# A change to a kernel

A Trainium2 kernel in Tile. Each change is traced through the code before it is run; then its result is given, and at the end why.

## The inputs

From the reference program:

~~~python
kernel_name = 'mk_gnn_preln_d1_gnn_r8_ca77dd'
_drawn_inputs = setup_inputs
def setup_inputs(seed: int=0):
    np.random.seed(seed)
    _w = jnp.asarray
    def _rec_inputs():
        import jax
        import jax.numpy as jnp
        _gk = jax.random.key(seed)
        x = -0.000202 + 1 * jax.random.normal(jax.random.fold_in(_gk, 1), (6250, 128), jnp.float32)
        src = jax.random.randint(jax.random.fold_in(_gk, 2), (200000,), 0, 6250, jnp.int32)
        dst = jnp.minimum((6250 * jax.random.uniform(jax.random.fold_in(_gk, 3), (200000,)) ** 2.0).astype(jnp.int32), 49999)
        _o = jnp.argsort(dst, stable=True)
        src = src[_o]
        dst = dst[_o]
        edge_attr_20 = jax.random.uniform(jax.random.fold_in(_gk, 11), (200000, 20), jnp.float32, 0.0, 1)
        edge_weight1 = jax.random.uniform(jax.random.fold_in(_gk, 13), (200000, 1), jnp.float32, 0.0, 1)
        return (x, src, dst, edge_attr_20, edge_weight1)
    x, src, dst, edge_attr_20, edge_weight1 = _rec_inputs()
    def _L0_gnn_setup():
        import jax, jax.numpy as jnp
        import numpy as np
        N_ATOMS = 6250
        N_PAIRS = 200000
        F = 128
        NF = 128
        RBF = 20
        LOG2 = float(np.log(2.0))
        def shifted_softplus(x):
            return jax.nn.softplus(x) - LOG2
        key = jax.random.key(seed)
        ks = jax.random.split(key, 12)
        inv = lambda n: 1.0 / np.sqrt(n)
        return {'atomic_embedding': jax.random.normal(ks[0], (N_ATOMS, F), jnp.float32), 'pair_indices': jax.random.randint(ks[1], (2, N_PAIRS), 0, N_ATOMS, jnp.int32), 'f_ij': jax.random.uniform(ks[2], (N_PAIRS, RBF), jnp.float32), 'f_ij_cutoff': jax.random.uniform(ks[3], (N_PAIRS, 1), jnp.float32), 'W_in': jax.random.normal(ks[4], (F, NF), jnp.float32) * inv(F), 'W_f1': jax.random.normal(ks[5], (RBF, NF), jnp.float32) * inv(RBF), 'b_f1': jnp.zeros((NF,), jnp.float32), 'W_f2': jax.random.normal(ks[6], (NF, NF), jnp.float32) * inv(NF), 'b_f2': jnp.zeros((NF,), jnp.float32), 'W_o1': jax.random.normal(ks[7], (NF, F), jnp.float32) * inv(NF), 'b_o1': jnp.zeros((F,), jnp.float32), 'W_o2': jax.random.normal(ks[8], (F, F), jnp.float32) * inv(F), 'b_o2': jnp.zeros((F,), jnp.float32)}
    _L0_gnn_all = _L0_gnn_setup()
    _L0_gnn_in = {k: v for k, v in _L0_gnn_all.items() if k in ('W_in', 'W_f1', 'b_f1', 'W_f2', 'b_f2', 'W_o1', 'b_o1', 'W_o2', 'b_o2')}
    del _L0_gnn_all
    return {'x': x, 'src': src, 'dst': dst, 'edge_attr_20': edge_attr_20, 'edge_weight1': edge_weight1, 'L0_gnn_W_in': _L0_gnn_in['W_in'], 'L0_gnn_W_f1': _L0_gnn_in['W_f1'], 'L0_gnn_b_f1': _L0_gnn_in['b_f1'], 'L0_gnn_W_f2': _L0_gnn_in['W_f2'], 'L0_gnn_b_f2': _L0_gnn_in['b_f2'], 'L0_gnn_W_o1': _L0_gnn_in['W_o1'], 'L0_gnn_b_o1': _L0_gnn_in['b_o1'], 'L0_gnn_W_o2': _L0_gnn_in['W_o2'], 'L0_gnn_b_o2': _L0_gnn_in['b_o2']}
def setup_inputs(seed=0):
    import zlib
    import numpy as np
    out = dict(_drawn_inputs(seed))
    spreads = {'L0_gnn_b_f1': (0.0, 0.1),
     'L0_gnn_b_f2': (0.0, 0.1),
     'L0_gnn_b_o1': (0.0, 0.1),
     'L0_gnn_b_o2': (0.0, 0.1)}
    factors = {}
    for name, (base, spread) in spreads.items():
        noise = np.random.default_rng([zlib.crc32(name.encode()), seed]).standard_normal(out[name].shape)
        drawn = base * np.exp(spread * noise) if base else spread * noise
        out[name] = jnp.asarray(drawn.astype(out[name].dtype))
    for name, factor in factors.items():
        out[name] = (out[name] * factor).astype(out[name].dtype)
    return out
~~~

## The kernel

This version passes the check below.

~~~python
from contextlib import ExitStack
import concourse.bass as bass
import concourse.tile as tile
from concourse import mybir
from concourse._compat import with_exitstack
F32 = mybir.dt.float32
BF16 = mybir.dt.bfloat16
I32 = mybir.dt.int32
I16 = mybir.dt.int16
F16 = mybir.dt.float16
AF = mybir.ActivationFunctionType
ALU = mybir.AluOpType
AX = mybir.AxisListType
PSUM = bass.MemoryType.PSUM
DRAM = bass.MemoryType.DRAM
SP = mybir.EngineType.SP
EPS = 1e-5
P = 128
SC = 1024
SEG = 512
DENSE_RATE = 2.2
PREP_GAP = 18
WIN = 42
NR = 3 * WIN
NACC = 4
EARLY_N = 256
@with_exitstack
def tile_gnn(ctx: ExitStack, tc: tile.TileContext, x, fB, cT, srcT, srcr, dstr, win_, wf1, wf2, bias, bo1c, wo1,
             wo2, consts, ident, out, n_edges):
    nc = tc.nc
    N = out.shape[0]
    NP = x.shape[0]
    NB, RB, BE = fB.shape
    EP = NB * BE
    KF = 6 * RB
    K1 = KF + 3
    FE = RB * BE // P
    NSC = EP // SC
    HALF = NSC // 2
    NCH = -(-n_edges // P)
    NQ = -(-NCH // 4)
    NPT = NP // P
    groups = node_groups(NP)
    tgroups = [(g * 512, min(4, (NP - g * 512) // P)) for g in range(-(-NP // 512))]
    NG = len(groups)
    caps = base_caps(NP, NSC)
    ACC_R = NP + P
    ZR = 10 if ACC_R % 10 == 0 else 1
    K1_END, K2_END, K3_END = 0, 8, 64
    Z2, Z3 = (0, 0, 1, 1, 1), (4, 6, 8, 10, 11)
    CE = min(128, EP // P)
    spread = big(NSC)
    rounds, dense_units = dense_plan(NQ, NCH, NP, NG) if spread else ([], {})
    dense_slot = {q: (k, j) for k, qs in enumerate(rounds) for j, q in enumerate(qs)}
    order = {}
    for q in range(NQ):
        if q not in dense_slot:
            for c in range(min(4, NCH - 4 * q)):
                order[4 * q + c] = len(order)
    RET = max(120, len(order) - 48)
    cp = ctx.enter_context(tc.tile_pool(name="cp", bufs=1))
    dp = ctx.enter_context(tc.tile_pool(name="dp", bufs=1, space=DRAM))
    ld = ctx.enter_context(tc.tile_pool(name="ld", bufs=3))
    wk = ctx.enter_context(tc.tile_pool(name="wk", bufs=2))
    sp_ = ctx.enter_context(tc.tile_pool(name="sp", bufs=4))
    ps = ctx.enter_context(tc.tile_pool(name="ps", bufs=2, space=PSUM))
    accs = []
    for k in range(NACC):
        a_ = dp.tile([ACC_R, P], F32, name=f"acc{k}")
        accs.append(a_)
    tab = dp.tile([NP * 3, P], BF16, name="tab")
    reld = dp.tile([NSC, SC], BF16, name="reld")
    src16 = dp.tile([NSC, SC], I16, name="src16")
    fsd = dp.tile([NB, 6, RB * BE], BF16, name="fsd")
    con = cp.tile([P, 16], F32, name="con")
    loads = {}
    st = {}
    fst = {}
    idt = cp.tile([P, P], F32, name="idt")
    x_sb = cp.tile([P, NPT, P], F32, name="x_sb")
    win_sb = cp.tile([P, P], F32, name="win_sb")
    w1f = cp.tile([K1, P], F32, name="w1f")
    w2 = cp.tile([P, P], F32, name="w2")
    bf = cp.tile([3, P], F32, name="bf")
    bo2b = cp.tile([P, P], F32, name="bo2b")
    bo1_sb = cp.tile([P, 1], F32, name="bo1_sb")
    srcT_sb = cp.tile([P, EP // P], I32, name="srcT_sb")
    cT_sb = cp.tile([P, EP // P], F32, name="cT_sb")
    wo1_sb = cp.tile([P, P], F32, name="wo1_sb")
    wo2_sb = cp.tile([P, P], F32, name="wo2_sb")
    accT = cp.tile([P, NP], F32, name="accT")
    zero = accT[:, :ACC_R // ZR] if ZR > 1 else cp.tile([P, ACC_R], F32, name="zero")
    iot = cp.tile([P, 512], F16, name="iot")
    rowid = con[:, 0:1]
    wgt = con[:, 1:2]
    wgt2 = con[:, 2:3]
    trash = con[:, 3:4]
    half = con[:, 4:5]
    def zero_piece(eng, k, j, parts=1):
        v = accs[k].rearrange("(p t) f -> p (t f)", p=P).rearrange("p (r e) -> r p e", r=ZR)
        w = ACC_R // ZR // parts
        for h in range(parts):
            eng.dma_start(v[j][:, h * w:(h + 1) * w], zero[:, :w])
    def xt_load(g):
        o, T = groups[g]
        nc.sync.dma_start(x_sb[:, o // P:o // P + T], x[o:o + T * P, :].rearrange("(t p) f -> p t f", p=P))
    pst = {}
    def prep_stat(g):
        o, T = groups[g]
        bn = wk.tile([P, 4, 6], F32, tag="bn", name="bn", bufs=1)
        mv = wk.tile([P, 4, 2], F32, tag="mv", name="mv", bufs=1)
        for t in range(T):
            nc.vector.bn_stats(bn[:, t], x_sb[:, o // P + t])
        for t in range(T):
            nc.vector.bn_aggr(mv[:, t], bn[:, t])
        var = wk.tile([P, 4], F32, tag="var", name="var", bufs=1)
        nc.vector.tensor_scalar(var[:, :T], mv[:, :T, 1], EPS, None, op0=ALU.add)
        pst[g] = {"mv": mv, "var": var}
    def prep_rs0(g):
        T = groups[g][1]
        r0 = wk.tile([P, 4], F32, tag="r0", name="r0", bufs=1)
        nc.scalar.activation(r0[:, :T], pst[g]["var"][:, :T], AF.Ln)
        nc.scalar.activation(r0[:, :T], r0[:, :T], AF.Exp, scale=-0.5)
        pst[g]["r0"] = r0
    def prep_norm(g):
        o, T = groups[g]
        rs = wk.tile([P, 4], F32, tag="rs", name="rs", bufs=1)
        r0 = pst[g]["r0"]
        nc.vector.tensor_tensor(rs[:, :T], r0[:, :T], r0[:, :T], op=ALU.mult)
        nc.vector.tensor_tensor(rs[:, :T], rs[:, :T], pst[g]["var"][:, :T], op=ALU.mult)
        nc.vector.tensor_scalar(rs[:, :T], rs[:, :T], -0.5, 1.5, op0=ALU.mult, op1=ALU.add)
        nc.vector.tensor_tensor(rs[:, :T], rs[:, :T], r0[:, :T], op=ALU.mult)
        xn = wk.tile([P, 4, P], F32, tag="rm", name="xn", bufs=1)
        for t in range(T):
            nc.vector.tensor_scalar(xn[:, t], x_sb[:, o // P + t], pst[g]["mv"][:, t, 0:1], rs[:, t:t + 1],
                                    op0=ALU.subtract, op1=ALU.mult)
        pst[g]["xn"] = xn
    def prep_tp(g):
        T = groups[g][1]
        hps = ps.tile([P, 4, P], F32, tag="W", name="hps")
        for t in range(T):
            nc.tensor.transpose(hps[:, t, :], pst[g]["xn"][:, t, :], idt)
        pst[g]["hps"] = hps
    def prep_relu(g):
        T = groups[g][1]
        h = wk.tile([P, 4, P], F32, tag="h", name="h", bufs=1)
        nc.scalar.activation(h[:, :T], pst[g]["hps"][:, :T], AF.Relu)
        pst[g]["h"] = h
    def prep_mm(g):
        T = groups[g][1]
        xps = ps.tile([P, 4, P], F32, tag="W", name="xps")
        for t in range(T):
            nc.tensor.matmul(xps[:, t, :], pst[g]["h"][:, t, :], win_sb, start=True, stop=True)
        pst[g]["xs"] = xps
    def prep_x1(g):
        T = groups[g][1]
        x3 = wk.tile([P, 4, 3, P], BF16, tag="x3", name="x3", bufs=1)
        nc.scalar.copy(x3[:, :T, 0], pst[g]["xs"][:, :T])
        pst[g]["x3"] = x3
    def prep_rm(g):
        T = groups[g][1]
        rm = wk.tile([P, 4, P], F32, tag="rm", name="rm", bufs=1)
        nc.vector.tensor_tensor(rm[:, :T], pst[g]["xs"][:, :T], pst[g]["x3"][:, :T, 0], op=ALU.subtract)
        pst[g]["rm"] = rm
    def prep_x2(g):
        T = groups[g][1]
        nc.scalar.copy(pst[g]["x3"][:, :T, 1], pst[g]["rm"][:, :T])
    def prep_x3(g):
        o, T = groups[g]
        w = T * P
        x3 = pst[g]["x3"]
        nc.vector.tensor_tensor(x3[:, :T, 2], pst[g]["rm"][:, :T], x3[:, :T, 1], op=ALU.subtract)
        tab_write(g)
    def tab_write(g):
        o, T = groups[g]
        nc.sync.dma_start(tab[o * 3:(o + T * P) * 3, :].rearrange("(t p k) f -> p t k f", t=T, k=3),
                          pst[g]["x3"][:, :T])
        del pst[g]
    def fb_load(b):
        t_ = ld.tile([P, FE], F32, tag="fb", name="fb", bufs=2)
        nc.sync.dma_start(t_, fB[b].rearrange("r e -> (r e)").rearrange("(p e) -> p e", p=P))
        fst[b] = {"f": t_}
    def fb_1(b):
        f3 = wk.tile([P, 3, FE], BF16, tag="f3", name="f3", bufs=2)
        nc.scalar.copy(f3[:, 0], fst[b]["f"])
        fst[b]["f3"] = f3
    def fb_2(b):
        fr = wk.tile([P, FE], F32, tag="fr", name="fr", bufs=1)
        nc.vector.tensor_tensor(fr, fst[b]["f"], fst[b]["f3"][:, 0], op=ALU.subtract)
        fst[b]["fr"] = fr
    def fb_3(b):
        nc.scalar.copy(fst[b]["f3"][:, 1], fst[b]["fr"])
    def fb_4(b):
        f3 = fst[b]["f3"]
        nc.vector.tensor_tensor(f3[:, 2], fst[b]["fr"], f3[:, 1], op=ALU.subtract)
        v = fsd[b].rearrange("g (p e) -> p g e", p=P)
        nc.sync.dma_start(v[:, 0:3], f3[:, 0:1].to_broadcast([P, 3, FE]))
        nc.sync.dma_start(v[:, 3:5], f3[:, 1:2].to_broadcast([P, 2, FE]))
        nc.sync.dma_start(v[:, 5:6], f3[:, 2:3])
        del fst[b]
    def load_sc(s):
        n = min(SC, NQ * SEG - s * SC)
        pp, hh, nh = s % HALF, s // HALF, n // SEG
        top = caps[s]
        ft = fts[s % len(fts)]
        b, o = s * SC // BE, s * SC % BE
        nc.sync.dma_start(ft[:KF, :n], fsd[b].rearrange("g (r e) -> (g r) e", r=RB)[:, o:o + n])
        sb = ld.tile([P, SC], I16, tag="sb", name="sb")
        nc.sync.dma_start(sb[:, :n], src16[s:s + 1, :n].to_broadcast([P, n]))
        rb = ld.tile([NR, SC], BF16, tag="rb", name="rb")
        nc.sync.dma_start(rb[:, :n], reld[s:s + 1, :n].to_broadcast([NR, n]))
        wn = ld.tile([NR, 2, P], BF16, tag="wn", name="wn")
        _, regs = nc.values_load_multi_w_load_instructions(
            base_i[pp:pp + 1, hh, 0:nh], engines=[SP], min_val=0, max_val=top,
            skip_runtime_bounds_check_because="clamped on the chip to [0, top]")
        for j in range(nh):
            nc.sync.dma_start(wn[:, j, :], tab[bass.ds(regs[j] * 3, NR), :])
        loads[s] = (ft, sb, rb, wn)
    def s1_pe(q):
        ft = loads[q // 2][0]
        j = q % 2
        z = ps.tile([P, 512], F32, tag="z", name="z")
        nc.tensor.matmul(z, ws, ft[:K1, j * SEG:(j + 1) * SEG], start=True, stop=True)
        st[q] = {"z": z}
    def s1_exp(q):
        e = wk.tile([P, 512], F32, tag="e", name="e")
        nc.scalar.activation(e, st[q]["z"], AF.Abs)
        nc.scalar.activation(e, e, AF.Exp, scale=-1.0)
        st[q]["e"] = e
    def s1_ln(q):
        l = wk.tile([P, 512], F32, tag="l", name="l")
        nc.scalar.activation(l, st[q]["e"], AF.Ln, bias=half, scale=0.5)
        st[q]["l"] = l
    def s1_oh(q):
        rb = loads[q // 2][2]
        j = q % 2
        oh = wk.tile([NR, 512], BF16, tag="oh", name="oh")
        nc.vector.tensor_scalar(oh, rb[:, j * SEG:(j + 1) * SEG], rowid[:NR], None, op0=ALU.is_equal)
        st[q]["oh"] = oh
    def s1_eq(q):
        if q in dense_slot:
            return
        sb = loads[q // 2][1]
        j = q % 2
        eq = wk.tile([P, 4, P], F32, tag="eq", name="eq", bufs=3)
        nc.vector.tensor_tensor(eq, sb[:, j * SEG:(j + 1) * SEG].rearrange("p (c i) -> p c i", c=4),
                                srcT_sb[:, q * 4:q * 4 + 4].unsqueeze(2).to_broadcast([P, 4, P]), op=ALU.is_equal)
        st[q]["eq"] = eq
    def s1_guard(q):
        a = wk.tile([P, 512], F32, tag="a", name="a")
        nc.vector.scalar_tensor_tensor(a, st[q]["z"], 0.0, st[q]["l"], op0=ALU.max, op1=ALU.add)
        st[q]["a"] = a
    def nchunks(q):
        return min(4, NCH - 4 * q)
    def s2_pe_x(q):
        wn = loads[q // 2][3]
        j = q % 2
        xg = ps.tile([P, 4, P], F32, tag="xg", name="xg", bufs=1)
        for c in range(4):
            nc.tensor.matmul(xg[:, c, :], st[q]["oh"][:, c * P:(c + 1) * P], wn[:, j, :], start=True, stop=True)
        st[q]["xg"] = xg
    def s2_pe_w(q):
        W = ps.tile([P, 4, P], F32, tag="W", name="W")
        nc.tensor.matmul(W.rearrange("p c f -> p (c f)"), ones3[:, :P], b2rep.rearrange("k c f -> k (c f)"),
                         start=True, stop=False)
        for c in range(4):
            nc.tensor.matmul(W[:, c, :], st[q]["a"][:, c * P:(c + 1) * P], w2, start=False, stop=(c == 3))
        st[q]["W"] = W
    def s2_copy(q):
        xc = wk.tile([P, 4, P], F32, tag="xc", name="xc")
        for c in range(4):
            nc.scalar.mul(xc[:, c, :], st[q]["xg"][:, c, :], cT_sb[:, 4 * q + c:4 * q + c + 1])
        st[q]["xc"] = xc
    def s2_m(q):
        m = ms[q % 3]
        nc.vector.tensor_tensor(m[:, :, :P], st[q]["W"], st[q]["xc"], op=ALU.mult)
        st[q]["m"] = m
    def s3_pe(q):
        if q in dense_slot:
            return
        m = st[q]["m"]
        st[q]["p"] = []
        for h in range(2):
            pp = ps.tile([P, 2, 256], F32, tag="P", name="pp")
            for c in range(2):
                k = 2 * h + c
                nc.tensor.matmul(pp[:, c, :129], st[q]["eq"][:, k, :], m[:, k, :129], start=True, stop=True)
            st[q]["p"].append(pp)
    def s3_copy(q, h):
        if q in dense_slot:
            if h == 0:
                s4_part(q, 0)
            return
        if h == 0:
            st[q]["s"] = sp_.tile([P, 4, 132], F32, tag="s", name="s")
        nc.scalar.copy(st[q]["s"][:, 2 * h:2 * h + 2, :129], st[q]["p"][h][:, :, :129])
    def s3_idx(q):
        if q in dense_slot:
            s4_rem(q, 1)
            return
        s = st[q]["s"]
        jf = sp_.tile([P, 4], F32, tag="jf", name="jf")
        if late.get("jg") != q // 8:
            late["jg"] = q // 8
            late["jd"] = sp_.tile([P, 32], F32, tag="jd", name="jd", bufs=2)
            q8 = q // 8 * 32
            n8 = min(32, EP // P - q8)
            nc.vector.tensor_scalar(late["jd"][:, :n8], srcT_sb[:, q8:q8 + n8], trash, None, op0=ALU.subtract)
        jd = late["jd"][:, 4 * (q % 8):4 * (q % 8) + 4]
        ji = sp_.tile([P, 4], I32, tag="ji", name="ji")
        nc.vector.scalar_tensor_tensor(jf, s[:, :, 128], wgt2, jd, op0=ALU.is_lt, op1=ALU.mult)
        nc.vector.tensor_scalar(ji, jf, trash, None, op0=ALU.add)
        st[q]["ji"] = ji
    def acc_of(k):
        if k < K1_END:
            return 0
        if k < K2_END:
            return k % 2
        if k < K3_END:
            return k % 3
        if k < RET:
            return k % 4
        return 1 + k % 3
    def s4_part(q, k):
        r_, j = dense_slot[q]
        if j == 0 and k == 0:
            parts[r_] = wk.tile([P, 8, 3, P], BF16, tag="parts", name="parts")
            sfs[r_] = wk.tile([P, 8], F32, tag="sf", name="sf")
        src_ = st[q]["m"][:, :, :P] if k == 0 else st[q]["rem"]
        nc.scalar.copy(parts[r_][:, 4 * j:4 * j + 4, k], src_)
    def s4_rem(q, k):
        r_, j = dense_slot[q]
        pt = parts[r_][:, 4 * j:4 * j + 4]
        if k == 1:
            rem = wk.tile([P, 4, P], F32, tag="rem", name="rem", bufs=1)
            nc.vector.tensor_tensor(rem, st[q]["m"][:, :, :P], pt[:, :, 0], op=ALU.subtract)
            nc.vector.tensor_copy(sfs[r_][:, 4 * j:4 * j + 4], srcT_sb[:, 4 * q:4 * q + 4])
            st[q]["rem"] = rem
        else:
            nc.vector.tensor_tensor(pt[:, :, 2], st[q]["rem"], pt[:, :, 1], op=ALU.subtract)
            del st[q]
    def unit_oh(u):
        r_, b, d = u
        w = min(512, NP - b * 512)
        oh = wk.tile([P, 512], BF16, tag="doh", name="doh", bufs=6)
        nc.vector.tensor_scalar(oh[:, :w], iot[:, :w], float(512 * b), sfs[r_][:, d:d + 1], op0=ALU.add,
                                op1=ALU.is_equal)
        dst_[u] = oh
    def unit_mm(u):
        r_, b, d = u
        w = min(512, NP - b * 512)
        if d == 0:
            dst_["dn"] = ps.tile([P, 512], F32, tag="dn", name="dn", bufs=1)
        oh = dst_.pop(u)
        for k in range(3):
            nc.tensor.matmul(dst_["dn"][:, :w], parts[r_][:, d, k], oh[:, :w], start=(d == 0 and k == 0),
                             stop=(d == 7 and k == 2))
    def unit_evac(r_, b):
        w = min(512, NP - b * 512)
        v = accT[:, b * 512:b * 512 + w]
        nc.vector.tensor_tensor(v, dst_.pop("dn")[:, :w], v, op=ALU.add)
    parts, sfs, dst_ = {}, {}, {}
    def s3_scatter(q):
        if q in dense_slot:
            return
        for c in range(nchunks(q)):
            nc.gpsimd.indirect_dma_start(
                out=accs[acc_of(order[4 * q + c])][:, :],
                out_offset=bass.IndirectOffsetOnAxis(ap=st[q]["ji"][:, c:c + 1], axis=0), in_=st[q]["s"][:, c, :P],
                in_offset=None, compute_op=ALU.add)
        del st[q]
    idx = {}
    late = {}
    def load_idx(s):
        dst_sb = wk.tile([HALF, SC], I32, tag="parts", name="dst_sb")
        nc.sync.dma_start(dst_sb, dstr[s * HALF:(s + 1) * HALF])
        src_i = wk.tile([HALF, SC], I32, tag="parts", name="src_i")
        nc.sync.dma_start(src_i, srcr[s * HALF:(s + 1) * HALF])
        idx[s] = (dst_sb, src_i)
    def src_cast(s):
        s16 = wk.tile([HALF, SC], I16, tag="s16", name="s16", bufs=1)
        nc.vector.tensor_copy(s16, idx[s][1])
        nc.sync.dma_start(src16[s * HALF:(s + 1) * HALF, :], s16)
    with tc.manual_schedule():
        nc.scalar.preload_act_table_set("natural_log_exp_and_others")
        nc.gpsimd.memset(zero, 0.0)
        fb_load(0)
        xt_load(0)
        nc.scalar.dma_start(con, consts)
        nc.sync.dma_start(idt, ident)
        load_idx(0)
        nc.sync.dma_start(win_sb, win_)
        nc.sync.dma_start(w1f, wf1)
        nc.sync.dma_start(srcT_sb[:, :CE], srcT[:, :CE])
        nc.sync.dma_start(w2, wf2)
        nc.sync.dma_start(bf, bias[0:1, :].to_broadcast([3, P]))
        nc.sync.dma_start(cT_sb[:, :CE], cT[:, :CE])
        for j in range(ZR):
            zero_piece(nc.gpsimd, 0, j)
        for j in range(ZR):
            zero_piece(nc.gpsimd, 1, j, 2)
        base_i = cp.tile([HALF, 2, 2], I32, name="base_i")
        ext = cp.tile([HALF, 4], F32, name="ext")
        onesc = cp.tile([P, 1], F32, name="onesc")
        ones3 = cp.tile([3, 512], BF16, name="ones3")
        nc.vector.memset(onesc, 1.0)
        fts = []
        for i in range(3):
            ft_ = cp.tile([P, SC], BF16, name=f"ft{i}")
            fts.append(ft_)
        def split3(dst, src, rows, c0, tag):
            p = cp.tile([rows, 3, P], BF16, name=f"{tag}_parts")
            r = cp.tile([rows, P], F32, name=f"{tag}_rem")
            nc.vector.tensor_copy(p[:, 0], src)
            nc.vector.tensor_tensor(r, src, p[:, 0], op=ALU.subtract)
            nc.vector.tensor_copy(p[:, 1], r)
            nc.vector.tensor_tensor(p[:, 2], r, p[:, 1], op=ALU.subtract)
            nc.vector.tensor_scalar(dst, p[:, 0], con[:rows, c0:c0 + 1], None, op0=ALU.mult)
            for k in range(1, 3):
                nc.vector.scalar_tensor_tensor(dst, p[:, k], con[:rows, c0 + k:c0 + k + 1], dst, op0=ALU.mult,
                                               op1=ALU.add)
        def rel(s):
            dst_sb = idx[s][0]
            nc.vector.tensor_scalar(base_i[:, s, :], dst_sb[:, ::SEG], con[:HALF, 5 + s:6 + s], 0.0, op0=ALU.min,
                                    op1=ALU.max)
            rel_f = wk.tile([HALF, SC], F32, tag="rel_f", name="rel_f", bufs=1)
            nc.vector.tensor_tensor(
                rel_f.rearrange("p (h e) -> p h e", h=2), dst_sb.rearrange("p (h e) -> p h e", h=2),
                base_i[:, s, :].unsqueeze(2).to_broadcast([HALF, 2, SEG]), op=ALU.subtract)
            rel_b = wk.tile([HALF, SC], BF16, tag="rel_b", name="rel_b", bufs=1)
            nc.vector.tensor_scalar(rel_b, rel_f, 255.0, None, op0=ALU.min)
            nc.sync.dma_start(reld[s * HALF:(s + 1) * HALF, :], rel_b)
            return rel_f
        def rel_ext(s, rel_f):
            nc.vector.tensor_reduce(ext[:, s:s + 1], rel_f, axis=AX.X, op=ALU.max)
            nc.vector.tensor_reduce(ext[:, 2 + s:3 + s], rel_f, axis=AX.X, op=ALU.min)
        if NB > 1:
            fb_load(1)
        fb_1(0)
        prep_stat(0)
        prep_rs0(0)
        fb_2(0)
        prep_norm(0)
        prep_tp(0)
        fb_3(0)
        prep_relu(0)
        prep_mm(0)
        fb_4(0)
        rel0 = rel(0)
        prep_x1(0)
        src_cast(0)
        prep_rm(0)
        prep_x2(0)
        ws = cp.tile([K1, P], BF16, name="ws")
        split3(ws, w1f, K1, 7, "w1")
        prep_x3(0)
        nc.vector.memset(fts[0][96:P, :], 1.0)
        load_sc(0)
        nc.vector.memset(ones3, 1.0)
        b2p = cp.tile([3, P], BF16, name="b2p")
        split3(b2p, bf, 3, 10, "b2")
        b2rep = cp.tile([3, 4, P], BF16, name="b2rep")
        nc.vector.tensor_copy(b2rep, b2p.unsqueeze(1).to_broadcast([3, 4, P]))
        ms = []
        for i in range(3):
            m_ = cp.tile([P, 4, 132], F32, name=f"m{i}")
            nc.vector.tensor_copy(m_[:, :, 128:129], wgt.unsqueeze(1).to_broadcast([P, 4, 1]))
            ms.append(m_)
        nc.vector.memset(fts[1][96:P, :], 1.0)
        nc.vector.memset(fts[2][96:P, :], 1.0)
        if NQ > 2:
            load_sc(1)
        hooks = {}
        def at(i, point, fn, *a):
            hooks.setdefault((i, point), []).append((fn, a))
        def run(i, point):
            for fn, a in hooks.pop((i, point), []):
                fn(*a)
        def late_cols():
            nc.sync.dma_start(srcT_sb[:, CE:], srcT[:, CE:])
            nc.sync.dma_start(cT_sb[:, CE:], cT[:, CE:])
        if spread:
            at(3, "D2", rel_ext, 0, rel0)
        else:
            rel_ext(0, rel0)
        if CE < EP // P:
            at(20, "L", late_cols)
        def second_half():
            r = rel(1)
            src_cast(1)
            rel_ext(1, r)
        if spread:
            at(12, "L", load_idx, 1)
            at(14, "D2", second_half)
        else:
            load_idx(1)
            second_half()
        for j in range(ZR):
            at(Z2[j // 2] if spread else 0, "L", zero_piece, nc.sync, 2, j)
        for j in range(ZR):
            at(Z3[j // 2] if spread else 0, "L", zero_piece, nc.sync, 3, j)
        for g in range(1, NG):
            if not spread:
                xt_load(g)
                for fn in (prep_stat, prep_rs0, prep_norm, prep_tp, prep_relu, prep_mm, prep_x1, prep_rm, prep_x2,
                           prep_x3):
                    fn(g)
                continue
            t0 = prep_start(g)
            at(t0 - 3, "L", xt_load, g)
            at(t0 - 1, "D2", prep_stat, g)
            at(t0, "A1", prep_rs0, g)
            at(t0, "D2", prep_norm, g)
            at(t0 + 1, "PE2", prep_tp, g)
            at(t0 + 2, "A1", prep_relu, g)
            at(t0 + 2, "PE2", prep_mm, g)
            at(t0 + 3, "A1", prep_x1, g)
            at(t0 + 3, "D1", prep_rm, g)
            at(t0 + 3, "A2", prep_x2, g)
            at(t0 + 3, "D2", prep_x3, g)
        for b in range(1, NB):
            t0 = max(1, 8 * b - 12)
            if b > 1:
                at(max(0, t0 - 3), "L", fb_load, b)
            at(t0, "A1", fb_1, b)
            at(t0, "D2", fb_2, b)
            at(t0 + 1, "A1", fb_3, b)
            at(t0 + 1, "D2", fb_4, b)
        mid = NQ // 2 if spread else 0
        nc.vector.memset(accT[:, ACC_R // ZR:] if ZR > 1 else accT, 0.0)
        nc.gpsimd.iota(iot, pattern=[[1, 512]], base=0, channel_multiplier=0, allow_small_or_imprecise_dtypes=True)
        def late_loads():
            nc.sync.dma_start(bo2b, bias[1:2, :].to_broadcast([P, P]))
            nc.sync.dma_start(bo1_sb, bo1c)
            nc.sync.dma_start(wo1_sb, wo1)
            nc.sync.dma_start(wo2_sb, wo2)
        def r0_load(g):
            o, T = tgroups[g]
            t_ = ld.tile([P, 4, P], F32, tag="f3", name="r0t", bufs=2)
            nc.sync.dma_start(t_[:, :T], accs[0][o:o + T * P, :].rearrange("(t p) f -> p t f", p=P))
            pst["r", g] = t_
        def r0_tp(g):
            T = tgroups[g][1]
            tp = ps.tile([P, 4, P], F32, tag="dn", name="rtp", bufs=1)
            for t in range(T):
                nc.tensor.transpose(tp[:, t, :], pst["r", g][:, t, :], idt)
            pst["p", g] = tp
        def r0_add(g):
            o, T = tgroups[g]
            v = accT[:, o:o + T * P]
            nc.vector.tensor_tensor(v, pst["p", g].rearrange("p t f -> p (t f)")[:, :T * P], v, op=ALU.add)
        def x_bias(t):
            n = min(4, NPT - t)
            v = x_sb[:, t:t + n]
            nc.vector.tensor_tensor(v, v, bo2b.unsqueeze(1).to_broadcast([P, n, P]),
                                    op=ALU.add)
        at(mid, "L", late_loads)
        for t in range(0, NPT, 4):
            i = mid + 8 * (t // 4) if spread else 0
            at(min(i + 4, NQ + 1), "D2", x_bias, t)
        for g in range(len(tgroups)):
            i = NQ - (len(order) - RET) // 4 + 3 + g // 2 if spread else NQ + 2
            at(min(i, NQ + 2), "L", r0_load, g)
            at(min(i + 2, NQ + 3), "PE2", r0_tp, g)
            at(min(i + 3, NQ + 4), "D1", r0_add, g)
        for q in dense_slot:
            at(q + 3, "A1", s4_part, q, 1)
            at(q + 3, "D1", s4_rem, q, 2)
        for i, us in dense_units.items():
            for u in us:
                at(i - 1, "D1", unit_oh, u)
                at(i, "PE2", unit_mm, u)
                if u[2] == 7:
                    at(i + 1, "D0", unit_evac, u[0], u[1])
        for i in range(NQ + 5):
            if i % 2 == 0 and i // 2 + 2 <= (NQ - 1) // 2:
                load_sc(i // 2 + 2)
            run(i, "L")
            run(i, "D0")
            if i < NQ:
                s1_pe(i)
                s1_exp(i)
                s1_ln(i)
                s1_oh(i)
                s1_eq(i)
            run(i, "A1")
            run(i, "D1")
            if 0 <= i - 1 < NQ:
                s2_pe_x(i - 1)
                s2_pe_w(i - 1)
                s2_copy(i - 1)
            if i < NQ:
                s1_guard(i)
            if 0 <= i - 1 < NQ:
                s2_m(i - 1)
            if 0 <= i - 2 < NQ:
                s3_pe(i - 2)
                s3_copy(i - 2, 0)
                s3_copy(i - 2, 1)
            run(i, "PE2")
            run(i, "A2")
            if 0 <= i - 2 < NQ:
                s3_idx(i - 2)
            run(i, "D2")
            if 0 <= i - 2 < NQ:
                s3_scatter(i - 2)
        assert not hooks, hooks.keys()
    flagf = cp.tile([HALF, 4], F32, name="flagf")
    nc.vector.tensor_scalar(flagf[:, 0:2], ext[:, 0:2], float(WIN), None, op0=ALU.is_ge)
    nc.vector.tensor_scalar(flagf[:, 2:4], ext[:, 2:4], 0.0, None, op0=ALU.is_lt)
    fps = ps.tile([1, 4], F32, tag="xg", name="fps", bufs=1)
    nc.tensor.matmul(fps, onesc[:HALF], flagf, start=True, stop=True)
    flag1 = cp.tile([1, 1], F32, name="flag1")
    nc.vector.tensor_reduce(flag1, fps, axis=AX.X, op=ALU.max)
    flagi = cp.tile([1, 1], I32, name="flagi")
    nc.vector.tensor_scalar(flagi, flag1, 0.0, float(NCH), op0=ALU.is_gt, op1=ALU.mult)
    trips = nc.values_load(flagi, min_val=0, max_val=NCH, skip_runtime_bounds_check_because="0 or the number of chunks")
    with tc.For_i(0, trips, 1) as ci:
        dcol = wk.tile([P, 1], I32, bufs=1, tag="dcol", name="dcol")
        nc.sync.dma_start(dcol, dstr.rearrange("s (e o) -> (s e) o", o=1)[bass.ds(ci * P, P), :])
        rcol = wk.tile([P, 1], BF16, bufs=1, tag="rcol", name="rcol")
        nc.sync.dma_start(rcol, reld.rearrange("s (e o) -> (s e) o", o=1)[bass.ds(ci * P, P), :])
        scol = wk.tile([P, 1], I32, bufs=1, tag="scol", name="scol")
        nc.sync.dma_start(scol, srcr.rearrange("s (e o) -> (s e) o", o=1)[bass.ds(ci * P, P), :])
        ccol = wk.tile([P, 1], F32, bufs=1, tag="ccol", name="ccol")
        nc.sync.dma_start(ccol, cT[:, bass.ds(ci, 1)])
        sb = wk.tile([P, P], I32, bufs=1, tag="fsb", name="fsb")
        nc.sync.dma_start(sb, srcr.rearrange("s e -> (s e)")[bass.ds(ci * P, P)].unsqueeze(0).to_broadcast([P, P]))
        ft = wk.tile([P, P], BF16, bufs=1, tag="fft", name="fft")
        nc.vector.memset(ft[96:P, :], 1.0)
        fsel = fsd.rearrange("b g (r e) -> b (g r) e", r=RB)
        nc.sync.dma_start(ft[:KF, :], fsel[bass.ds(ci // (BE // P), 1), :, bass.ds((ci % (BE // P)) * P, P)]
                          .rearrange("o m e -> (o m) e"))
        x3 = wk.tile([P, 3, P], BF16, bufs=1, tag="fx3", name="fx3")
        nc.gpsimd.indirect_dma_start(out=x3.rearrange("p k f -> p (k f)"), out_offset=None,
                                     in_=tab.rearrange("(n k) f -> n (k f)", k=3),
                                     in_offset=bass.IndirectOffsetOnAxis(ap=dcol[:, 0:1], axis=0))
        ok = wk.tile([P, 4], F32, bufs=1, tag="ok", name="ok")
        nc.vector.tensor_scalar(ok[:, 0:1], rcol, float(WIN), None, op0=ALU.is_ge)
        nc.vector.tensor_scalar(ok[:, 1:2], rcol, 0.0, None, op0=ALU.is_lt)
        nc.vector.tensor_tensor(ok[:, 2:3], ok[:, 0:1], ok[:, 1:2], op=ALU.add)
        nc.vector.tensor_tensor(ok[:, 3:4], ok[:, 2:3], ccol, op=ALU.mult)
        xw = wk.tile([P, P], F32, bufs=1, tag="fxw", name="fxw")
        nc.vector.tensor_tensor(xw, x3[:, 0], x3[:, 1], op=ALU.add)
        nc.vector.tensor_tensor(xw, xw, x3[:, 2], op=ALU.add)
        z = ps.tile([P, P], F32, tag="z", name="fz")
        nc.tensor.matmul(z, ws, ft[:K1, :], start=True, stop=True)
        e = wk.tile([P, P], F32, bufs=1, tag="fe", name="fe")
        nc.scalar.activation(e, z, AF.Abs)
        nc.scalar.activation(e, e, AF.Exp, scale=-1.0)
        nc.scalar.activation(e, e, AF.Ln, bias=half, scale=0.5)
        a = wk.tile([P, P], F32, bufs=1, tag="fa", name="fa")
        nc.vector.scalar_tensor_tensor(a, z, 0.0, e, op0=ALU.max, op1=ALU.add)
        W = ps.tile([P, P], F32, tag="W", name="fW")
        nc.tensor.matmul(W, ones3[:, :P], b2rep[:, 0, :], start=True, stop=False)
        nc.tensor.matmul(W, a, w2, start=False, stop=True)
        m = wk.tile([P, 132], F32, bufs=1, tag="fm", name="fm")
        nc.vector.tensor_copy(m[:, 128:129], wgt)
        nc.vector.scalar_tensor_tensor(m[:, :P], W, ok[:, 3:4], xw, op0=ALU.mult, op1=ALU.mult)
        eq = wk.tile([P, P], F32, bufs=1, tag="feq", name="feq")
        nc.vector.tensor_tensor(eq, sb, scol.to_broadcast([P, P]), op=ALU.is_equal)
        pp = ps.tile([P, 132], F32, tag="P", name="fpp")
        nc.tensor.matmul(pp[:, :129], eq, m[:, :129], start=True, stop=True)
        s = wk.tile([P, P], F32, bufs=1, tag="fs", name="fs")
        nc.scalar.copy(s, pp[:, :P])
        dlt = wk.tile([P, 2], F32, bufs=1, tag="dlt", name="dlt")
        nc.vector.tensor_scalar(dlt[:, 0:1], scol, trash, None, op0=ALU.subtract)
        nc.vector.scalar_tensor_tensor(dlt[:, 1:2], pp[:, 128:129], wgt2, dlt[:, 0:1], op0=ALU.is_lt, op1=ALU.mult)
        ji = wk.tile([P, 1], I32, bufs=1, tag="fji", name="fji")
        nc.vector.tensor_scalar(ji, dlt[:, 1:2], trash, None, op0=ALU.add)
        nc.gpsimd.indirect_dma_start(out=accs[1][:, :], out_offset=bass.IndirectOffsetOnAxis(ap=ji[:, 0:1], axis=0),
                                     in_=s, in_offset=None, compute_op=ALU.add)
    with tc.manual_schedule():
        tl = {}
        def t_load(g):
            o, T = tgroups[g]
            al = []
            for k in range(1, NACC):
                t_ = ld.tile([P, 4, P], F32, tag=("sb", "rb", "fb")[k - 1], name=f"a{k}", bufs=(3, 3, 2)[k - 1])
                nc.sync.dma_start(t_[:, :T], accs[k][o:o + T * P, :].rearrange("(t p) f -> p t f", p=P))
                al.append(t_)
            tl[g] = {"a": al}
        def t_sum1(g):
            o, T = tgroups[g]
            a1, a2, a3 = tl[g]["a"]
            nc.gpsimd.tensor_tensor(a2[:, :T], a2[:, :T], a3[:, :T], op=ALU.add)
        def t_sum2(g):
            T = tgroups[g][1]
            a1, a2, _ = tl[g]["a"]
            nc.vector.tensor_tensor(a1[:, :T], a1[:, :T], a2[:, :T], op=ALU.add)
        def t_tp(g):
            T = tgroups[g][1]
            tp = ps.tile([P, 4, P], F32, tag="P", name="tp")
            for t in range(T):
                nc.tensor.transpose(tp[:, t, :], tl[g]["a"][0][:, t, :], idt)
            tl[g]["tp"] = tp
        def t_cp(g):
            w = tgroups[g][1] * P
            o = tgroups[g][0]
            oT = wk.tile([P, 512], F32, tag="xc", name="oT")
            nc.vector.tensor_tensor(oT[:, :w], tl[g]["tp"].rearrange("p t f -> p (t f)")[:, :w], accT[:, o:o + w],
                                    op=ALU.add)
            tl[g]["oT"] = oT
        def t_z(g):
            w = tgroups[g][1] * P
            z = ps.tile([P, 512], F32, tag="z", name="tz")
            nc.tensor.matmul(z[:, :w], wo1_sb, tl[g]["oT"][:, :w], start=True, stop=True)
            e = wk.tile([P, 512], F32, tag="e", name="te")
            nc.scalar.activation(e[:, :w], z[:, :w], AF.Abs, bias=bo1_sb)
            r = wk.tile([P, 512], F32, tag="eq", name="tr", bufs=3)
            nc.scalar.activation(r[:, :w], z[:, :w], AF.Relu, bias=bo1_sb)
            tl[g].update(r=r, e=e)
        def t_ln(g):
            w = tgroups[g][1] * P
            e = tl[g]["e"]
            nc.scalar.activation(e[:, :w], e[:, :w], AF.Exp, scale=-1.0)
            l = wk.tile([P, 512], F32, tag="l", name="tl")
            nc.scalar.activation(l[:, :w], e[:, :w], AF.Ln, bias=half, scale=0.5)
            tl[g]["l"] = l
        def t_act(g):
            w = tgroups[g][1] * P
            a = wk.tile([P, 512], F32, tag="a", name="ta")
            nc.vector.tensor_tensor(a[:, :w], tl[g]["r"][:, :w], tl[g]["l"][:, :w], op=ALU.add)
            tl[g]["act"] = a
        def t_y(g):
            W = ps.tile([P, 4, P], F32, tag="W", name="tW")
            for t in range(tgroups[g][1]):
                nc.tensor.matmul(W[:, t, :], tl[g]["act"][:, t * P:(t + 1) * P], wo2_sb, start=True, stop=True)
            tl[g]["W"] = W
        def t_out(g):
            o, T = tgroups[g]
            w = T * P
            y = wk.tile([P, 4, P], F32, tag="parts", name="y")
            nc.vector.tensor_tensor(y[:, :T], tl[g]["W"][:, :T], x_sb[:, o // P:o // P + T, :], op=ALU.add)
            full = min(T, max(0, (N - o) // P))
            if full:
                nc.sync.dma_start(out[o:o + full * P, :].rearrange("(t p) f -> p t f", p=P), y[:, :full])
            rest = min(N - o, w) - full * P
            if rest > 0:
                nc.sync.dma_start(out[o + full * P:o + full * P + rest, :], y[:rest, full, :])
        TG = len(tgroups)
        for j in range(-3, TG + 4):
            if 0 <= j + 3 < TG:
                t_load(j + 3)
            if 0 <= j + 1 < TG:
                t_sum1(j + 1)
            if 0 <= j < TG:
                t_sum2(j)
            if 0 <= j - 3 < TG:
                t_act(j - 3)
            if 0 <= j - 2 < TG:
                t_z(j - 2)
            if 0 <= j - 1 < TG:
                t_tp(j - 1)
                t_cp(j - 1)
            if 0 <= j - 2 < TG:
                t_ln(j - 2)
            if 0 <= j - 3 < TG:
                t_y(j - 3)
            if 0 <= j - 4 < TG:
                t_out(j - 4)
def dense_plan(nq, nch, n, ng):
    nb = -(-n // 512)
    rounds, units, qs = [], {}, [20, 36]
    credit, i, end = 0.0, 42, nq - 20
    q0 = 0
    while True:
        seq = [(len(rounds), (b + 2) % nb, d) for b in range(nb) for d in range(8)]
        k, plan = 0, {}
        while k < len(seq) and i < end:
            credit = min(3.0, credit + DENSE_RATE)
            while credit >= 1.0 and k < len(seq):
                plan.setdefault(i, []).append(seq[k])
                credit -= 1.0
                k += 1
                if seq[k - 1][2] == 7:
                    break
            i += 1
        if k < len(seq):
            return rounds, units
        for j, us in plan.items():
            units.setdefault(j, []).extend(us)
        start = min(plan)
        rounds.append(qs)
        qs = [start + 8, start + 24]
        if qs[-1] + 6 > i or max(qs) >= nq - 2:
            return rounds, units
def node_groups(n):
    first = min(EARLY_N, n)
    return [(0, first // P)] + [(o, min(4, (n - o) // P)) for o in range(first, n, 512)]
def big(n_sc):
    return n_sc >= 64
def prep_start(g):
    return 6 + PREP_GAP * (g - 1)
def base_caps(n, n_sc):
    groups = node_groups(n)
    caps = []
    for s in range(n_sc):
        ready = n
        if big(n_sc) or s < 2:
            for g in range(1, len(groups)):
                if prep_start(g) + 3 >= 2 * s - 4:
                    ready = groups[g][0]
                    break
        caps.append(ready - WIN)
    return caps
def _layout(inputs):
    import numpy as np
    p = "L0_gnn_"
    x = np.asarray(inputs["x"])
    src, dst = np.asarray(inputs["src"]), np.asarray(inputs["dst"])
    f, c = np.asarray(inputs["edge_attr_20"]), np.asarray(inputs["edge_weight1"])
    n, e = x.shape[0], src.shape[0]
    rb = f.shape[1]
    be = 4 * SC
    np_ = -(-n // P) * P
    ep = -(-e // be) * be
    pad = ep - e
    xp = np.pad(x, ((0, np_ - n), (0, 0)))
    fp = np.pad(f, ((0, pad), (0, 0)))
    srcp = np.pad(src, (0, pad))
    dstp = np.pad(dst, (0, pad), mode="edge")
    n_sc = ep // SC
    caps = np.array(base_caps(np_, n_sc), np.float32)
    lane = np.arange(P)
    con = np.zeros((P, 16), np.float32)
    con[:, 0] = lane // 3
    con[:, 1] = np.power(3.0, 63.0 - lane)
    con[:, 2] = 2.0 * con[:, 1]
    con[:, 3] = np_ + lane
    con[:, 4] = 0.5
    con[:n_sc // 2, 5] = caps[:n_sc // 2]
    con[:n_sc // 2, 6] = caps[n_sc // 2:]
    part = np.array([0, 1, 2, 0, 1, 0])
    for r in range(6 * rb + 3):
        con[r, 7 + (part[r // rb] if r < 6 * rb else r - 6 * rb)] = 1.0
    for r in range(3):
        con[r, 10 + r] = 1.0
    idt = np.eye(P).astype(np.float32)
    wf1, bf1 = np.asarray(inputs[p + "W_f1"]), np.asarray(inputs[p + "b_f1"])
    return {
        "x": xp,
        "fB": fp.reshape(-1, be, rb).transpose(0, 2, 1),
        "cT": np.pad(c[:, 0], (0, pad)).reshape(-1, P).T,
        "srcT": srcp.reshape(-1, P).T,
        "srcr": srcp.reshape(-1, SC),
        "dstr": dstp.reshape(-1, SC),
        "win": np.asarray(inputs[p + "W_in"]),
        "wf1": np.concatenate([wf1] * 6 + [bf1[None]] * 3, 0),
        "wf2": np.asarray(inputs[p + "W_f2"]),
        "bias": np.stack([np.asarray(inputs[p + "b_f2"]), np.asarray(inputs[p + "b_o2"])]),
        "bo1": np.asarray(inputs[p + "b_o1"]).reshape(-1, 1),
        "wo1": np.asarray(inputs[p + "W_o1"]),
        "wo2": np.asarray(inputs[p + "W_o2"]),
        "consts": con,
        "ident": idt,
    }
def kernel(**inputs):
    import numpy as np
    import concourse.bacc as bacc
    from concourse.bass_utils import run_bass_kernel_spmd
    n_nodes, n_edges = inputs["x"].shape[0], inputs["src"].shape[0]
    nc = bacc.Bacc("TRN2", target_bir_lowering=False, num_devices=1)
    arrays, args = {}, []
    for name, a in _layout(inputs).items():
        a = np.ascontiguousarray(a)
        arrays[f"in_{name}_dram"] = a
        args.append(nc.dram_tensor(f"in_{name}_dram", a.shape, mybir.dt.from_np(a.dtype), kind="ExternalInput").ap())
    args.append(nc.dram_tensor("out_0_dram", (n_nodes, P), F32, kind="ExternalOutput").ap())
    with tile.TileContext(nc) as tc:
        tile_gnn(tc, *args, n_edges)
    r = run_bass_kernel_spmd(nc, [arrays], core_ids=[0])
    return r.results[0]["out_0_dram"]
~~~

## The check

Each version is built for the chip and then run in the instruction-level simulator with its race detector on. The run must end, and the outputs must be finite and agree with the reference within bounds. A version can fail by a data race, a semaphore race, a deadlock, NaN or inf, wrong values, a read of memory that it has not written, or a refusal by the build. The simulator fills memory that was never written with NaN and refuses most reads of bytes that still belong to an earlier tile. Tile gives a tile its slot at its first write; tiles of one tag take their slots in the order in which the code first writes them, while other ready work may be reordered; a deadlock over slots is found when the kernel is built.

## Change 1, to the kernel above

~~~diff
--- before.py
+++ after.py
@@ -18,7 +18,9 @@
 P = 128
 SC = 1024
 SEG = 512
-DENSE_RATE = 2.2
+SLOW = (2, 2, 2, 2)
+FAST = (3, 3, 2)
+FIRST = ([1, 3], [5, 7])
 PREP_GAP = 18
 WIN = 42
 NR = 3 * WIN
@@ -50,7 +52,7 @@
     Z2, Z3 = (0, 0, 1, 1, 1), (4, 6, 8, 10, 11)
     CE = min(128, EP // P)
     spread = big(NSC)
-    rounds, dense_units = dense_plan(NQ, NCH, NP, NG) if spread else ([], {})
+    rounds, dense_units = dense_plan(NQ, NP, prep_start(NG)) if spread else ([], {})
     dense_slot = {q: (k, j) for k, qs in enumerate(rounds) for j, q in enumerate(qs)}
     order = {}
     for q in range(NQ):
@@ -759,32 +761,26 @@
                 t_y(j - 3)
             if 0 <= j - 4 < TG:
                 t_out(j - 4)
-def dense_plan(nq, nch, n, ng):
+def dense_plan(nq, n, busy):
     nb = -(-n // 512)
-    rounds, units, qs = [], {}, [20, 36]
-    credit, i, end = 0.0, 42, nq - 20
-    q0 = 0
+    rounds, units = [], {}
+    i = 8
     while True:
-        seq = [(len(rounds), (b + 2) % nb, d) for b in range(nb) for d in range(8)]
-        k, plan = 0, {}
-        while k < len(seq) and i < end:
-            credit = min(3.0, credit + DENSE_RATE)
-            while credit >= 1.0 and k < len(seq):
-                plan.setdefault(i, []).append(seq[k])
-                credit -= 1.0
-                k += 1
-                if seq[k - 1][2] == 7:
-                    break
-            i += 1
-        if k < len(seq):
+        r, start, plan = len(rounds), i, []
+        for b in range(nb):
+            pat = SLOW if i < busy else FAST
+            d = 0
+            for k in pat:
+                plan += [(i, (r, (b + 2) % nb, d + j)) for j in range(k)]
+                d += k
+                i += 1
+        qs = FIRST[r] if r < 2 else [prev + 8, prev + 24]
+        prev = start
+        if i > nq - 16:
             return rounds, units
-        for j, us in plan.items():
-            units.setdefault(j, []).extend(us)
-        start = min(plan)
+        for j, u in plan:
+            units.setdefault(j, []).append(u)
         rounds.append(qs)
-        qs = [start + 8, start + 24]
-        if qs[-1] + 6 > i or max(qs) >= nq - 2:
-            return rounds, units
 def node_groups(n):
     first = min(EARLY_N, n)
     return [(0, first // P)] + [(o, min(4, (n - o) // P)) for o in range(first, n, 512)]
~~~

### Trace

1. The diff, hunk by hunk.
 - Constants: `DENSE_RATE` goes; `SLOW`, `FAST` and `FIRST = ([1, 3], [5, 7])` come. They set the pace of the dense units and which quads q feed rounds 0 and 1.
 - Call: `dense_plan(NQ, NP, prep_start(NG))` touches `rounds`, `dense_units`, `dense_slot`, `order` and `RET`.
 - `dense_plan` body: a new schedule. It moves the first writes of tags `parts`, `sf`, `doh`, `rem` and `dn`, and the accumulations into `accT`.

2. Sizes. NP = 49*128 = 6272. EP = 49*4096 = 200704, so NB = 49, NSC = 196, HALF = 98 and `spread` is true. NCH = 1563 and NQ = 391. Node groups: 256, then 6016 in steps of 512, so NG = 13 and busy = 6 + 18*12 = 222. nb = 13.

3. The plan by hand. Round 0: i = 8, each block takes four trips (`SLOW`), 13 blocks cover i = 8..59, quads [1, 3]. Round 1: 60..111, quads [5, 7]. Round 2: `prev` = 60, quads [68, 84], units 112..163. Round 3: quads [120, 136], starts at 164; its blocks starting before 222 take four trips, later ones three. Is `prev` unbound on r = 0? No: `FIRST[r] if r < 2` is taken, and `prev = start` follows. The exit `if i > nq - 16` drops a round that would end past 375. SLOW sums to 8 and FAST sums to 8, so d runs 0..7 and never crosses a block.

4. Are the data of a round complete before its units? For q = 3, `s4_part(q, 0)` runs at i = 5, `s4_rem(q, 1)` at i = 5, and part 1 and rem 2 at i = 6. The first `unit_oh` comes at i - 1 = 7, D1. Complete. For q = 84 the last part is at i = 87, before 111. Complete too.

5. Tag `dn`, bufs=1: can a block's start overwrite the previous sum? The last unit of block one is at i = 11, its `unit_evac` at i = 12 under D0, and the next block's `unit_mm` at i = 12 under PE2, written after. One PSUM tile is open at a time, and within it `start` only at d = 0, k = 0. At the tail, `r0_tp` uses `dn` from about 384, after the last admitted round. That holds.

6. Tag `doh`, bufs=6: at most three units per trip, with each one-hot built one trip earlier, so at most about six are live. At FAST, trip i builds the next trip's units at D1 before it consumes its own at PE2: 3 + 3 = 6. It fits.

7. `accT` also serves as `zero` in columns 0..639 (ACC_R = 6400, ZR = 10). Zero pieces are sent until i = 11. The block order `(b + 2) % nb` starts at column 1024 and reaches block 0 in trips 52..55, so blocks 0 and 1 come well after. That suspicion closes.

8. Tag `parts`, in `wk` with bufs=2. Its users in code order matter, since `load_idx` writes the same tag: `dst_sb = wk.tile([HALF, SC], I32, tag="parts", ...)` and `src_i` likewise. Users: `load_idx(0)` takes both slots before the loop. `src_cast(0)` and `rel(0)` read them before the loop, so they free up. `rel_ext(0, rel0)` reads only `rel_f`.
 - i = 3: `s4_part(1, 0)` allocates `parts[0]`, in a slot of `load_idx(0)`.
 - i = 7: `s4_part(5, 0)` allocates `parts[1]`, in the other slot.
 - i = 12, point "L": `at(12, "L", load_idx, 1)` writes a new `dst_sb` and a new `src_i` of this tag.

9. When do those two slots come free? `parts[0]` is last read by `unit_mm` of round 0's last unit at i = 59; `parts[1]` at i = 111. So `dst_sb` of `load_idx(1)` cannot be written until PE has run trip 59. Under the removed plan the first quads were [20, 36], so `parts[0]` was first written at i = 22, after `load_idx(1)` at 12 and `second_half` at 14. The new quads 1, 3, 5, 7 put both rounds ahead of it.

10. Is it only a long wait, or a cycle? The loop is inside `with tc.manual_schedule():`, so each engine's instructions are taken in the order written.
 - The sync queue at i = 12 holds `nc.sync.dma_start(dst_sb, ...)`, waiting for the release of `parts[0]`. Behind it sit later `load_sc` calls: at i = 12 `load_sc(8)` is written just before, and `load_sc(9)` comes at i = 14.
 - PE at trip 59 lies behind `s1_pe(18)`, which needs `fts` filled by `load_sc(9)`, which is behind the stuck DMA. The release of `parts[0]` therefore depends on a DMA queued behind its own waiter.
 - On the Vector engine, `second_half` at i = 14 (D2) reads `idx[1][0]` in `rel(1)`. The `unit_oh` calls for trips 16..59 are written after it, and the `unit_mm` at 59 needs them. That closes a second cycle.

11. Could reordering of ready work escape it? Tag order is fixed by the code: `parts[0]`, `parts[1]`, `dst_sb`, `src_i`, `parts[2]`. Escaping would need the sync and Vector work to pass the blocked entries, which a manual schedule does not offer. The Trainium skill's architecture page says each engine has its own instruction stream and synchronises through semaphores, so a blocked stream holds all that follows.

12. Remaining places. Tag `sf`, bufs=2, has only the rounds as users: round 2 writes it at about i = 70, after round 0 ends at 59. `rem`, bufs=1: each quad's `rem` dies one trip later, and the chosen quads are at least two apart. No operand changes shape, engine or dtype, and no space grows.

13. Weighing. The arithmetic of the plan, `dn`, `doh` and `accT` hold. The tag `parts` does not: two rounds hold both slots when `load_idx(1)` asks for them, and their release needs work behind that request. It is met on every schedule that keeps written order, at build time, before any value is compared. The forecast is a slot deadlock.

Verdict before the run: it deadlocks (chance of passing: 4 in 100).

### Result

The version deadlocked.

~~~text
DeadlockException: Deadlock detected!
Tile dst_sb_1008 (needed by I-1009, InstDMACopy from kernel.py::378) is waiting for a slot of tag 'parts' of pool 'wk' (bufs=2); all of that tag's slots are held by parts_440, parts_690.
If the tiles on a line above must be live at the same time, raise bufs= for their tag or give some of them another tag.
  line 866, in kernel: with tile.TileContext(nc) as tc:
~~~

## Trying a fix

Steps 8 to 10 found this: `dst_sb_1008`, from `load_idx(1)` at i = 12, waits in `wk` tag `parts` behind `parts_440` and `parts_690`, rounds 0 and 1. Its last reader must precede `parts[0]` at i = 3; moving it needs no extra space, but `rel_ext(0)` must move too for `rel_f`.

~~~diff
--- before.py
+++ after.py
@@ -483,5 +483,5 @@
             nc.sync.dma_start(cT_sb[:, CE:], cT[:, CE:])
         if spread:
-            at(3, "D2", rel_ext, 0, rel0)
+            at(0, "D2", rel_ext, 0, rel0)
         else:
             rel_ext(0, rel0)
@@ -493,6 +493,6 @@
             rel_ext(1, r)
         if spread:
-            at(12, "L", load_idx, 1)
-            at(14, "D2", second_half)
+            at(0, "L", load_idx, 1)
+            at(2, "D2", second_half)
         else:
             load_idx(1)
~~~

`rel(0)` and `src_cast(0)` free both slots before the loop. `second_half` reads their successors at i = 2, before `parts[0]` at i = 3 and `parts[1]` at i = 7. `rel_f` is free, since `rel_ext(0)` now runs at i = 0. No pool grows. The new early DMAs wait only for work written before them. Eight rounds fit by i = 373. An unseen order hazard or a value error in the new plan remains possible but looks small. Chance of passing: 90 in 100.

The patched version passed the check.

The pass confirms that requesting and reading the second index tiles before `parts[0]` cures the fault. The moved `rel_ext(0)` was not tested alone, and the patched version was not run on a chip. The cause's "Its last reader must precede `parts[0]`" is too strong: a separate tag would also do, at the price of space. The patch gives up the late placement of the second half's loads and Vector work, and keeps the whole new plan.

## Why change 1 failed

The deciding rule comes from the check's slot rule and the code: a tag with two slots cannot serve a third live tile, and in a manual schedule a wait for a slot never ends if the release depends on work queued behind the waiter. Before the change the first quads, `[20, 36]`, first wrote `parts[0]` at i = 22, after `load_idx(1)` at 12 and `second_half` at 14.

On a chip. The build stops while the instructions are being ordered, so no program exists and nothing reaches a chip.

The trace in hindsight. The forecast was right, and steps 8 to 10 decided it.

Step 3 misleads in "Round 3: ... later ones three". Its 13 blocks start at 164, 168, up to 212, all below 222, so all take four trips and the round ends at 215. The first three-trip block comes in round 4. The verdict does not depend on it.

Step 11's "which a manual schedule does not offer" was a guess about the builder; the deadlock agrees with it without proving it. The first failure settled nothing about `dn`, `doh` and `accT`. The patched version keeps the plan and passes, which agrees with steps 5 to 7.

To carry over. When a schedule change moves a use of a pool tag or makes its tiles live longer, list every user of that tag in written order and check that the slot each user needs is released by work that does not depend, directly or through another queue, on anything queued behind that user.
